# A change to a kernel

A Trainium2 kernel in raw Bass. Each change is traced through the code before it is run; then its result is given, and at the end why.

## The kernel

This version passes the check below. Parts that the changes do not touch are left out, as marked.

~~~python
import numpy as np
import concourse.bass as bass
from concourse import mybir
from contextlib import ExitStack
class Signal:
    def __init__(self, sem, per):
        self.sem, self.per = sem, per
    def at(self, batch, n):
        return batch * self.per + n
def build_sandwich(nc, X, Wq, bq, Wk, bk, Wv, bv, Wo, bo, rel_key, w_gate, w_up, w_down,
                   qW, qb, kW, kb, vW, vb, oW, ob, J, gate_w, w1, b1, w2, b2, out):
    f32, f32r, i32, u32 = mybir.dt.float32, mybir.dt.float32r, mybir.dt.int32, mybir.dt.uint32
    ALU = mybir.AluOpType
    ACT = mybir.ActivationFunctionType
    AXX = mybir.AxisListType.X
    B, S, E = X.shape
    P = 128
    T = S // P
    NREL, D = rel_key.shape
    H = E // D
    OCT = 2
    HO = H // OCT
    QB = 8
    QS = 2 * QB
    NST = S // QS
    SPT = P // QS
    BPT = P // QB
    RR = QB * D
    HID = w_gate.shape[0]
    FT = HID // P
    NF, NE, _ = w1.shape
    MF = NF // P
    GH = 4
    HG = H // GH
    GR = GH * D
    KC = S // P
    NCH = HG * KC * GH
    QD = E // 4
    SCALE = float(D) ** -0.5
    DEQ = 1.0 / 127.0
    LN_EPS, QN_EPS = 1e-5, 1e-6
    MASKED = -1e30
    TWO_PI = 2.0 * np.pi
    GELU_C, GELU_S = 0.044715, float(np.sqrt(2.0 / np.pi))
    NB = 4
    UP_BANKS, DOWN_BANKS = (0, 5), (6, 7)
    NUP = len(UP_BANKS)
    SLOTS = 2 * GH
    NT = (2 * S + NE * (P - 1)) // P
    ROWS = NT * P
    assert HO * D == RR == 64 and HO == QB and E == P
    AM, QV, QS_BANK, B7 = 4, 5, 6, 7
    FILLS = {"H": (2, 4, 6, 8, 10),
             "F": (0, 5, 7, 9, 11, 13, 15, 17, 19, 25, 27, 29, 31, 33, 35), "N": (0, 2, 7, 9, 14)}
    RANKED = 14
    LAST = B - 1
    BY_GELU = LAST - 1
    NX = NT + 4
    def plan(quat_first=False):
        SL = 2 * NST
        other = [[] for _ in range((B + 2) * SL)]
        def put(r, first, stage, b, n, every=1):
            if 0 <= b < B:
                for k in range(n):
                    other[r * SL + first + k * every].append((stage, b))
# ... lines 66 to 126 left out
    TURNS = {"H": (2,), "F": (5, 25), "N": (7,)}
    fill_no, turn_no, met, scattered_by = {}, {}, {}, {}
# ... lines 129 to 137 left out
    PREP = [("gate_up", 0), ("gate_up", 1), ("down", 2), ("small", None)]
    PREP += [(kind, e) for e in range(NE) for kind in ("w1", "w2")]
    NPREP = len(PREP)
    def take(stages, quat_first=False):
        begun = {}
        for stage, b in plan(quat_first):
            if stage in stages:
                if (stage, b) not in begun:
                    begun[stage, b] = stages[stage](b)
                next(begun[stage, b], None)
    ctx = ExitStack()
    with ctx:
        nc.disable_value_cache = True
        def sb(name, shape, dt=f32):
            return ctx.enter_context(nc.sbuf_tensor(name, shape, dt))
        def sem(name):
            return ctx.enter_context(nc.semaphore(name))
        ident = sb("ident", [P, P])
        ones = sb("ones", [1, P])
# ... lines 157 to 165 left out
        w_qkvo = sb("w_qkvo", [P, 4, P])
        q_bias = sb("q_bias", [P, 1])
        k_bias = sb("k_bias", [P, 1])
        v_bias = sb("v_bias", [P, 1])
# ... lines 170 to 175 left out
        o_bias = sb("o_bias", [1, P])
# ... lines 177 to 181 left out
        qbias_col = sb("qbias_col", [P, 3])
        j_sum = sb("j_sum", [1, 1])
        j_bias = sb("j_bias", [P, 1])
# ... lines 185 to 207 left out
        with ExitStack() as shared:
            b1_two = shared.enter_context(nc.sbuf_tensor("b1_two", [P, NE, P], f32r))
            b1_pick = shared.enter_context(nc.sbuf_tensor("b1_pick", [P, MF * P], f32r))
            b1_tile = shared.enter_context(nc.sbuf_tensor("b1_tile", [P, 4, P], f32r))
# ... lines 212 to 243 left out
        with ExitStack() as shared:
            k_parts = shared.enter_context(nc.sbuf_tensor("k_parts", [P, HG, S], f32r))
            q_heads = shared.enter_context(nc.sbuf_tensor("q_heads", [P, 2, GH, S], f32r))
# ... lines 247 to 252 left out
        def part(n):
            taken[0] += n
            return space[:, taken[0] - n:taken[0]]
# ... lines 256 to 270 left out
        k_dram, q_dram = [[nc.dram_tensor(f"{n}_parts_{b}", [H, 4, D, S], f32, kind="Internal").ap() for b in range(B)]
                          for n in "kq"]
        q_nat_dram = [nc.dram_tensor(f"q_by_token_{b}", [T, BPT, QB, OCT * D, HO], f32, kind="Internal").ap()
                      for b in range(B)]
        x_dram = [nc.dram_tensor(f"x_by_expert_{b}", [ROWS, P], f32, kind="Internal").ap() for b in range(LAST)]
        y_dram = [nc.dram_tensor(f"y_by_expert_{b}", [ROWS, P], f32, kind="Internal").ap() for b in range(LAST)]
# ... lines 277 to 288 left out
        before, all_ones = head_T[:, 0:P], head_T[:, P:2 * P]
# ... lines 290 to 292 left out
        both = head_T[:, o1:o1 + (T + 1) * NE].rearrange("p (t e) -> p t e", t=T + 1)
# ... lines 294 to 298 left out
        ps = ctx.enter_context(nc.psum_tensor("ps", [P, 8, 512], f32))
# ... lines 300 to 315 left out
        prep_ps = sem("prep_ps")
        prep_act, prep_dve = sem("prep_act"), sem("prep_dve")
        qb_ready = sem("qb_ready")
        signs_done = sem("signs_done")
        j_ready = sem("j_ready")
        bias_ps = sem("bias_ps")
        bias_ready = sem("bias_ready")
        pick_ready = sem("pick_ready")
        heads_zero = sem("heads_zero")
        b7_full = sem("b7_full")
        b7_free = sem("b7_free")
# ... lines 327 to 392 left out
        MATS = [qW, kW, vW, oW]
        QBIAS = [qb, kb, vb, ob]
        def quat_banks(b):
            return [QS_BANK] if b + 2 < B else [QS_BANK, 0]
        block = ctx.enter_context(nc.Block())
        @block.sync
        def _(sp):
# ... lines 400 to 422 left out
            def spread_k(b, hg):
                if b:
                    sp.wait_ge(s2_ready.sem, s2_ready.at(b - 1, (hg + 1) * GH * KC))
                sp.dma_start(k_parts[:, hg, :].bitcast(f32),
                             k_dram[b][hg * GH:(hg + 1) * GH].rearrange("g c d s -> (g c d) s")
                             ).then_inc(k_spread[hg].sem, 16)
            def spread_q(b, hg):
                if b * HG + hg >= 2:
                    sp.wait_ge(s2_ready.sem, s2_ready.at(b, (hg - 1) * GH * KC))
                for g in range(GH):
                    sp.dma_start(q_heads[g * GR:(g + 1) * GR, hg % 2, g, :].bitcast(f32),
                                 q_dram[b][hg * GH + g].rearrange("c d s -> (c d) s")).then_inc(q_spread[hg].sem, 16)
            def head(b):
                for _ in range(5):
                    yield
                sp.wait_ge(b7_free, fill_no["H", b, 4] + 1)
                sp.dma_start(q_nat_dram[b].rearrange("t n i e c -> (n i) t (e c)"), q_nat[:]).then_inc(q_nat_out.sem, 16)
                yield
            def relative(b):
                if b == 0:
                    sp.wait_ge(q_rel_zero, 1)
                sp.wait_ge(q_nat_out.sem, q_nat_out.at(b + 1, 0))
                for t in range(T):
                    if b * T + t >= 2:
                        sp.wait_ge(scores_ready.sem, scores_ready.at(b, SPT * (t - 1)))
                    for i in range(QB):
                        sp.dma_start(q_rel[i:P:QB, t % 2, :, i, :],
                                     q_nat_dram[b][t, :, i, :, :].rearrange("n e c -> e n c")).then_inc(q_rel_in[t % 2], 16)
                    yield
            def weights(b):
                sp.dma_start(w1_in, w1.rearrange("(m p) e d -> p m e d", p=P)).then_inc(ld_experts, 16)
                sp.dma_start(w2_in[:], w2).then_inc(ld_experts, 16)
                for m, w in enumerate(MATS):
                    for c in range(4):
                        rows = slice(c * QD, (c + 1) * QD)
                        for p0, n, by in ([(0, 4, 1)], [(0, 2, 2), (1, 2, 2)], [(0, 2, 1), (2, 2, 1)],
                                          [(i, 1, 1) for i in range(4)])[c]:
                            w0 = c ^ p0
                            sp.dma_start(w_quat[rows, m, p0:p0 + (n - 1) * by + 1:by, :],
                                         w[w0:w0 + (n - 1) * by + 1:by].rearrange("w d o -> d w o")
                                         ).then_inc(ld_quat, 16)
                for _ in range(45):
                    yield
                sp.wait_ge(heads_zero, 1)
                for b in range(LAST):
                    sp.dma_start(x_dram[b].rearrange("(p n) d -> p (n d)", p=P),
                                 q_heads[:].rearrange("p a g s -> p (a g s)")[:, 0:ROWS].bitcast(f32)
                                 ).then_inc(rows_zero, 16)
                yield
# ... lines 472 to 490 left out
            def quat(b):
                for hg in range(2, HG):
                    for _ in range(17 if hg == 2 else GH * KC):
                        yield
                    spread_q(b, hg)
                yield
            def by_expert(b):
                if b == 0:
                    sp.wait_ge(av_ps.sem, av_ps.at(B, 0))
                    for row in (0, GR):
                        sp.dma_start(b1_in2[row:row + MF], b1.rearrange("e (m f) -> m e f", m=MF)).then_inc(ld_b, 16)
                    sp.dma_start(b2_rep, b2.rearrange("(a e) d -> a e d", a=1).broadcast_to([P, NE, P])
                                 ).then_inc(ld_b, 16)
                sp.wait_ge(scattered.sem, scattered.at(b + 1, 0))
                def load(j):
                    if b * NT + j >= 3:
                        sp.wait_ge(xT_ps.sem, xT_ps.at(b, j - 2))
                    sp.dma_start(xg[:, j % 3, :], x_dram[b][j * P:(j + 1) * P, :]).then_inc(xg_in[j % 3], 16)
# ... lines 509 to 519 left out
            def store(b):
                sp.wait_ge(x_final.sem, b + 1)
                sp.dma_start(out[b].rearrange("(t p) e -> p t e", p=P), x_all[:, b, :, :]
                             ).then_inc(x_stored.sem, 16)
            def sums(b):
                for _ in range(T + 3):
                    yield
                store(b)
                yield
            def all_experts(b):
                for _ in range(NE):
                    yield
                store(b)
                yield
# ... lines 534 to 537 left out
        def _(pool):
            done = [0]
            def step(ins):
                done[0] += 1
                ins.then_inc(pool_step, 1)
                pool.wait_ge(pool_step, done[0])
            step(pool.memset(ident[:], 0.0))
            step(pool.affine_select(out=ident[:], in_=ident[:], compare_op=ALU.not_equal, fill=1.0,
                                    base=0, pattern=[[-1, P]], channel_multiplier=1))
            pool.memset(ones[:], 1.0).then_inc(consts_early, 1)
            step(pool.memset(eighth_mask[:], SCALE))
            for r in (0, RR):
# ... lines 550 to 580 left out
            def relative(b):
                for t in range(T):
                    pool.wait_ge(b7_free, fill_no["H", b, 6] + 1)
                    if b * T + t >= 2:
                        pool.wait_ge(scores_ready.sem, scores_ready.at(b, SPT * (t - 1)))
                    pool.tensor_tensor(
                        out=q_wide[:, t % 2, :, :, :],
                        in0=qT[:, t * P:(t + 1) * P].rearrange("p (n i) -> p n i", i=QB)
                        .unsqueeze(3).broadcast_to([P, BPT, QB, HO]),
                        in1=eighth_mask[:].unsqueeze(1).unsqueeze(1).broadcast_to([P, BPT, QB, HO]),
                        op=ALU.mult).then_inc(qwide_ready.sem, 1)
                    yield
            def attention(b):
                if b >= 1:
                    pool.wait_ge(pT_ps.sem, pT_ps.at(b, 0))
                pool.memset(probs[:, :, 0:P], 0.0).then_inc(probs_zero.sem, 1)
                pool.memset(probs[:, :, P:S], 0.0).then_inc(probs_zero.sem, 1)
                yield
            def weights(b):
                for _ in range(45):
                    yield
                pool.wait_ge(prep_dve, NPREP // 2)
                pool.wait_ge(prep_act, (NPREP + 1) // 2)
                pool.wait_ge(toep_dma, 16 * QB)
                pool.memset(q_heads[:].bitcast(f32), 0.0).then_inc(heads_zero, 1)
            def norm(b):
                for _ in range(2):
                    yield
                if b == 0:
                    pool.wait_ge(b7_free, fill_no["H", LAST, 10] + 1)
                    pool.memset(all_ones, 1.0)
                    step(pool.memset(before, 1.0))
# ... lines 613 to 661 left out
            def sums(b):
                for k in range(2):
                    pool.wait_ge(y_stored[k], 16 * (((b + 1) * NT + 1 - k) // 2))
                if b >= 2:
                    pool.wait_ge(x_final.sem, b - 1)
                for t in range(T):
                    for k in range(2):
                        pool.indirect_dma_start(
                            y_got[b % 2][:, t, k, :], None, y_dram[b],
                            bass.IndirectOffsetOnAxis(ap=row_no[:, b, t, k:k + 1], axis=0)
                        ).then_inc(y_gathered[b], 16)
                    yield
            take({"R": relative, "A": attention, "W": weights, "N": norm, "X": by_expert, "C": sums})
        def turned_bank(b, n, o):
            return (QV, QS_BANK)[o] if b == 1 else 2 * (n % 2) + o
        def copy_pT(eng, copy, o, done, b, n):
            eng.wait_ge(pT_ps.sem, pT_ps.at(b, OCT * n + o + 1))
            t, c = n // SPT, n // SPT + 1
            if n % SPT == 0 and b * T + t >= 1:
                eng.wait_ge(av_ps.sem, av_ps.at(b, t))
            copy(probsT[:, o, 0:c, :, (n % SPT) * QB:(n % SPT + 1) * QB].rearrange("p c (z h) i -> p (c z) h i", z=2),
                 ps[:, turned_bank(b, n, o), 0:c * P].rearrange("p (k i h) -> p k h i", i=QB, h=HO)
                 ).then_inc(done.sem, 1)
        def prep_copy(eng, copy, n, done):
            kind, a = PREP[n]
            eng.wait_ge(prep_ps, n + 1)
            bank = ps[:, QV + n % 2, :]
            if kind == "gate_up":
                last = copy((wgT, wuT)[a][:], bank[:, 0:HID])
            elif kind == "down":
                last = copy(wdT[:], bank[:, 0:FT * P].rearrange("p (f d) -> p f d", f=FT))
            elif kind == "small":
                copy(gateT[:], bank[:, 0:NE])
                last = copy(b1T[:], bank[:, NE:NE + MF * NE].rearrange("p (m e) -> p m e", m=MF))
            elif kind == "w1":
                last = copy(w1T[:, a, :], bank[:, :])
            else:
                last = copy(w2T[:, :, a, :], bank[:, :].rearrange("p (m d) -> p m d", m=MF))
            last.then_inc(done, 1)
        @block.scalar
        def _(act):
            def copy(o, i):
                return nc.scalar.activation(o, i, ACT.Copy)
            chain = [0]
            def step(ins):
                chain[0] += 1
                ins.then_inc(act_chain, 1)
                act.wait_ge(act_chain, chain[0])
# ... lines 710 to 714 left out
            for i in range(QB):
                if i == QB // 2:
                    act.wait_ge(j_ready, 1)
                    nc.scalar.activation(j_turn, j_row, ACT.Sin, accum_out=j_sum[:]).then_inc(j_ready, 1)
                    nc.scalar.preload_act_table_set("exp_and_others")
                c = S - QB - NREL + 1 + i
                act.dma_start(toep[i:P:QB, c:c + NREL], rel_rows[i:P:QB, :]).then_inc(toep_dma, 16)
            def full(stage, b, piece):
                act.wait_ge(b7_full, fill_no[stage, b, piece] + 1)
            bank7 = ps[:, B7, :]
            def head(b):
                for _ in range(3):
                    yield
                full("H", b, 2)
                copy(head_T[:], bank7).then_inc(b7_free, 1)
                yield
                yield
# ... lines 732 to 734 left out
                if b >= 1:
                    act.wait_ge(qwide_ready.sem, qwide_ready.at(b, 0))
                nc.scalar.activation(qT[:], bank7, ACT.Identity, bias=q_bias[:]).then_inc(b7_free, 1)
                yield
                yield
                full("H", b, 8)
                nc.scalar.activation(kT_two[:, b % 2, :], bank7, ACT.Identity, bias=k_bias[:])
                nc.scalar.activation(kT_far_two[:, b % 2, :], bank7, ACT.Identity, bias=far_bias[:]
                                     ).then_inc(b7_free, 1)
                yield
                yield
                full("H", b, 10)
                if b == 0:
                    act.wait_ge(consts_ready, 1)
                copy(v_two[:, b % 2, :, :, 0:D], bank7.rearrange("p (t h d) -> p t h d", t=T, d=D)
                     ).then_inc(b7_free, 1)
                yield
            def weights(b):
                for k in range(NPREP):
                    yield
                    if k % 2 == 0:
                        prep_copy(act, copy, k, prep_act)
                    yield
                yield
                act.wait_ge(bias_ps, 1)
                copy(qbias_col[:], ps[:, QV, 1:4])
                nc.scalar.mul(j_bias[:], ps[:, QV, 0:1], 0.1 / E).then_inc(bias_ready, 1)
                yield
            def attention(b):
                def exps(n):
                    act.wait_ge(max_ready.sem, max_ready.at(b, n + 1))
                    if n % SPT == 0:
                        act.wait_ge(probs_zero.sem, probs_zero.at(b, 1 if n == 0 else 2))
                    L = QS * (n + 1)
                    for o in range(OCT):
                        k = 2 * (n % 2) + o
                        if n >= 2:
                            act.wait_ge(pT_ps.sem, pT_ps.at(b, OCT * (n - 2) + o + 1))
                        nc.scalar.activation(probs[:, k, 0:L], ps[:, k, 0:L], ACT.Exp,
                                             bias=neg_max[:, n % 4, o:o + 1]).then_inc(exp_ready.sem, 1)
                exps(0)
                yield
                for n in range(NST):
                    yield
                    copy_pT(act, copy, 0, pT_first, b, n)
                    copy_pT(act, copy, 1, pT_second, b, n)
                    if n + 1 < NST:
                        exps(n + 1)
                    if n >= SPT and n % SPT == 2:
                        copy_attnT(b, n // SPT - 1)
                    yield
                for _ in range(5):
                    yield
                copy_attnT(b, T - 1)
                yield
            def copy_attnT(b, t):
                act.wait_ge(attnT_ps.sem, attnT_ps.at(b, t + 1))
                copy(attnT[:, t * P:(t + 1) * P].rearrange("p (n z i) -> p z n i", z=2, i=QB),
                     ps[:, AM, 0:P].rearrange("p (z n i) -> p z n i", z=2, i=QB)
                     ).then_inc(attnT_ready.sem, 1)
            def ffn(b):
                for _ in range(6):
                    yield
                full("F", b, 5)
                copy(xnT[:], bank7).then_inc(b7_free, 1)
                yield
                nc.scalar.preload_act_table_set("exp_and_others")
# ... lines 802 to 812 left out
                full("F", b, 25)
                copy(xnT[:], bank7).then_inc(b7_free, 1)
                yield
                nc.scalar.preload_act_table_set("natural_log_exp_and_others")
                for w in range(2):
# ... lines 818 to 822 left out
                    nc.scalar.activation(lin_sq, bank7, ACT.Square, bias=qbias_col[:, 1 - w:2 - w]
                                         ).then_inc(b7_free, 1)
                    yield
                    yield
                    full("F", b, 29 + 4 * w)
                    nc.scalar.activation(lin_sq, bank7, ACT.Ln, bias=eps_col[:]).then_inc(b7_free, 1)
                    act.wait_ge(b7_free, fill_no["F", b, 29 + 4 * w] + 1)
                    nc.scalar.activation(lin_sq, lin_sq, ACT.Exp, scale=-0.5).then_inc(qnorm_ready.sem, 1)
                    yield
                yield
                full("F", b, 35)
                copy(v2_two[:, b % 2, :, :, 0:D], bank7.rearrange("p (t h d) -> p t h d", t=T, d=D)
                     ).then_inc(b7_free, 1)
                yield
            def quat(b):
                banks = quat_banks(b)
                for i in range(NCH):
                    act.wait_ge(s2_ready.sem, s2_ready.at(b, i + 1))
                    if b * NCH + i >= SLOTS:
                        act.wait_ge(av2_ps.sem, av2_ps.at(b, i // GH - 1))
                    nc.scalar.activation(head_probs[:, i % SLOTS, :], ps[:, banks[i % len(banks)], :], ACT.Exp,
                                         bias=j_bias[:]).then_inc(e2_ready.sem, 1)
                    yield
            def norm(b):
                yield
                full("N", b, 0)
                copy(attnT2, bank7).then_inc(b7_free, 1)
                for _ in range(7):
                    yield
                full("N", b, 7)
                copy(xnT[:], bank7).then_inc(b7_free, 1)
                yield
                yield
# ... lines 856 to 899 left out
        def _(dve):
            chain = [0]
            def step(ins):
                chain[0] += 1
                ins.then_inc(dve_chain, 1)
                dve.wait_ge(dve_chain, chain[0])
            def full(stage, b, piece):
                dve.wait_ge(b7_full, fill_no[stage, b, piece] + 1)
            bank7 = ps[:, B7, :]
            def copy(o, i):
                return nc.vector.tensor_copy(o, i)
            nc.vector.memset(ps[:, AM, :], 0.0).then_inc(rep_ready, 1)
            dve.wait_ge(ld_attn, 9 * 16)
            copy(rel_first, rel_in[:, 0:1, :].broadcast_to([P, H, D])).then_inc(rep_ready, 1)
            for o in range(OCT):
                copy(rel_rep[:, :, o, :, :], rel_in[:].unsqueeze(3).broadcast_to([P, NREL // P, D, QB])
                     ).then_inc(rep_ready, 1)
            dve.wait_ge(rel_copied, 1)
            copy(toep[:, 0:NREL], rel_rows[:, 0:1].broadcast_to([P, NREL])).then_inc(toep_base, 1)
            copy(toep[:, NREL:S], rel_rows[:, NREL - 1:NREL].broadcast_to([P, S - NREL])).then_inc(toep_base, 1)
            BIG = 1.5 * 2.0 ** 23
            c1 = 6.28125
            c2 = float(np.float32(TWO_PI - c1))
            PI_IN = float(np.nextafter(np.float32(np.pi), np.float32(0)))
# ... lines 924 to 931 left out
            def carry_wait():
                return copy(spare[:, 0:1], ident[:, 0:1])
            def spread_of(src, mv):
                for t in range(T):
                    last = nc.vector.bn_stats(stats[:, t, :], src[:, t, :])
                step(last)
                carried = carry_wait()
                for t in range(T):
                    last = nc.vector.bn_aggr(mv[:, t, :], stats[:, t, :])
                step(last)
                return carried
# ... lines 943 to 959 left out
            def spread_xn(x, no):
                if no in scattered_by:
                    dve.wait_ge(scattered.sem, scattered.at(scattered_by[no], 0))
                for t in range(T):
                    nc.vector.tensor_scalar(xn[:, t, :], x[:, t, :], moments[:, t, 0:1], rstd[:, t:t + 1],
                                            ALU.subtract, ALU.mult).then_inc(xn_ready, 1)
            def add_normed(x, y, no, free):
# ... lines 967 to 976 left out
                if free:
                    carried.then_inc(b7_free, 1)
                yield
                root_of(moments, rstd[:])
# ... lines 981 to 986 left out
            def token_tiles(bank):
                return ps[:, bank, :].rearrange("p (t e) -> p t e", t=T)
            def head(b):
                dve.wait_ge(ld_x, 16 * (1 if b == 0 else B))
                spread_of(x_all[:, b, :, :], moments)
                yield
# ... lines 993 to 1004 left out
                nc.vector.scalar_tensor_tensor(
                    out=q_nat[:], in0=token_tiles(B7), scalar=SCALE, op0=ALU.mult, op1=ALU.add,
                    in1=q_bias_nat[:].rearrange("p o d c -> p (o d c)").unsqueeze(1).broadcast_to([P, T, P])
                    ).then_inc(b7_free, 1)
                yield
            SIGN = {0: "+---", 1: "+++-", 2: "+-++", 3: "++-+"}
            def weights(b):
                dve.wait_ge(ld_ffn, 3 * 16)
                nc.vector.tensor_scalar(wf_in, wi_in[:], DEQ, None, ALU.mult).then_inc(wf_ready, 1)
                for k in range(NPREP):
                    if k < 12:
                        w, part = k // 4 + 1, k % 4
                        src = qbias_in[:, :, 0, :] if w == 1 else qbias_row[:, :, part, :]
                        if part == 0 and w > 1:
                            dve.wait_ge(qb_ready, 4 * (w - 1))
                        nc.vector.tensor_tensor(out=qbias_row[:, :, part, :], in0=src, in1=qbias_in[:, :, w, :],
                                                op=ALU.add if SIGN[part][w] == "+" else ALU.subtract
                                                ).then_inc(qb_ready, 1)
                    elif k < 16:
                        if k == 12:
                            dve.wait_ge(ld_quat, 4 * 9 * 16)
                            dve.wait_ge(consts_ready, 1)
                        m = k - 12
                        nc.vector.tensor_tensor(out=w_quat[:, m, :, :], in0=w_quat[:, m, :, :],
                                                in1=signs[:].unsqueeze(2).broadcast_to([P, 4, QD]),
                                                op=ALU.mult).then_inc(signs_done, 1)
                    elif k == 16:
                        step(nc.vector.memset(xnT[:], 0.0))
                        step(nc.vector.memset(xnT[0:1, 0:P], 1.0))
                        step(nc.vector.memset(xnT[GR:GR + 1, 0:P], 1.0))
                        step(copy(bias_pick[:], xnT[:, 0:P]))
                        copy(bias_hl[:], xnT[:, P:3 * P].rearrange("p (a e) -> p a e", a=2)
                             ).then_inc(pick_ready, 1)
                        dve.wait_ge(pick_ready, 1)
                    yield
                    if k % 2:
                        prep_copy(dve, copy, k, prep_dve)
                    yield
                for _ in range(3):
                    yield
                dve.wait_ge(bias_ps, 2)
                both = ps[:, 6, 0:2 * P].rearrange("p (a e) -> p a e", a=2)
                step(copy(bias_hl[0:2 * GR, :, :], both[0:2 * GR, :, :]))
                nc.vector.tensor_tensor(out=bias_hl[GR:2 * GR, :, :], in0=both[GR:2 * GR, :, :],
                                        in1=bias_hl[GR:2 * GR, :, :].bitcast(f32), op=ALU.subtract
                                        ).then_inc(pick_ready, 1)
                yield
            def copy_outT(b, t):
                dve.wait_ge(av_ps.sem, av_ps.at(b, t + 1))
                copy(outT[:], ps[:, AM, :]).then_inc(outT_ready.sem, 1)
            def divide(bank, dst, slots):
                o = ps[:, bank, :].rearrange("p (k g r) -> p k g r", k=4, g=GH)
                step(nc.vector.reciprocal(slots, o[:, :, :, D]))
                return nc.vector.tensor_tensor(out=dst, in0=o[:, :, :, 0:D],
                                               in1=slots.unsqueeze(3).broadcast_to([P, 4, GH, D]), op=ALU.mult)
            def divide_tile(b, t):
                dve.wait_ge(turned_ps.sem, turned_ps.at(b, t + 1))
                divide(AM, attn[:].rearrange("p (k g d) -> p k g d", g=GH, d=D),
                       den[:].rearrange("p (k g) -> p k g", g=GH)).then_inc(attn_ready.sem, 1)
            def attention(b):
                def maxima(n):
                    dve.wait_ge(scores_ready.sem, scores_ready.at(b, n + 1))
                    if b * NST + n >= 4:
                        dve.wait_ge(exp_ready.sem, exp_ready.at(b, OCT * (n - 3)))
                    k = 2 * (n % 2)
                    nc.vector.tensor_reduce(neg_max[:, n % 4, :], ps[:, k:k + OCT, 0:QS * (n + 1)],
                                            axis=AXX, op=ALU.max, negate=True).then_inc(max_ready.sem, 1)
                maxima(0)
                yield
                for n in range(NST):
                    if n + 1 < NST:
                        maxima(n + 1)
                    yield
                    if n >= SPT and n % SPT == 0:
                        copy_outT(b, n // SPT - 1)
                    if n >= SPT and n % SPT == 1:
                        divide_tile(b, n // SPT - 1)
                    yield
                yield
                copy_outT(b, T - 1)
                yield
                yield
                divide_tile(b, T - 1)
                yield
            def ffn(b):
# ... lines 1090 to 1095 left out
                for f in range(FT):
                    yield
                    dve.wait_ge(ge_ready.sem, ge_ready.at(b, f + 1))
                    nc.vector.scalar_tensor_tensor(out=hid[:, f, :], in0=hid[:, f, :], scalar=1.0,
                                                   in1=bank7, op0=ALU.add, op1=ALU.mult).then_inc(b7_free, 1)
                    yield
                    yield
                    full("F", b, 9 + 4 * f)
                    nc.vector.scalar_tensor_tensor(out=hid[:, f, :], in0=hid[:, f, :], scalar=0.5,
                                                   in1=bank7, op0=ALU.mult, op1=ALU.mult).then_inc(b7_free, 1)
                    yield
                yield
# ... lines 1108 to 1125 left out
            def quat(b):
                for hg in range(HG):
                    for _ in range(18 if hg == 0 else 14):
                        yield
                    dve.wait_ge(av2_ps.sem, av2_ps.at(b, KC * (hg + 1)))
                    copy(outT2, ps[:, QV, :]).then_inc(outT2_ready.sem, 1)
                    yield
                    yield
# ... lines 1134 to 1138 left out
            def norm(b):
# ... lines 1140 to 1148 left out
                def per_token(a):
                    return a.broadcast_to([P, T, NE])
# ... lines 1151 to 1158 left out
                step(nc.vector.tensor_tensor(out=router[:], in0=router_e[:], in1=per_token(router_s[:, :, 0:1]),
                                             op=ALU.mult))
                carry_wait().then_inc(b7_free, 1)
                for t in range(T):
                    last = nc.vector.max(top8[:, t, :], router[:, t, :])
# ... lines 1164 to 1204 left out
                step(nc.vector.tensor_tensor(out=gates2[:], in0=gates2[:], in1=rank, op=ALU.mult))
                nc.vector.tensor_reduce(row_f[:, :, 0], gates[:], axis=AXX, op=ALU.add).then_inc(b7_free, 1)
                step(nc.vector.tensor_reduce(row_f[:, :, 1], gates2[:], axis=AXX, op=ALU.add))
                nc.vector.tensor_copy(row_no[:, b, :, :], row_f[:]).then_inc(rows_ready.sem, 1)
# ... lines 1209 to 1255 left out
            def finish(x, y, part_y):
                spread_of(y, moments)
                yield
                root_of(moments, rstd[:])
                for t in range(T):
                    last = nc.vector.tensor_scalar(part_y[:, t, :], y[:, t, :], moments[:, t, 0:1],
                                                   rstd[:, t:t + 1], ALU.subtract, ALU.mult)
                step(last)
                nc.vector.tensor_tensor(out=x, in0=x, in1=part_y, op=ALU.add).then_inc(x_final.sem, 1)
# ... lines 1265 to 1300 left out
        def _(pe):
# ... lines 1302 to 1305 left out
            def fill(stage, b, piece):
                if fill_no[stage, b, piece]:
                    pe.wait_ge(b7_free, fill_no[stage, b, piece])
            def turn(bank, no):
                for t in range(T):
                    pe.wait_ge(xn_ready, T * no + t + 1)
                    last = nc.tensor.transpose(ps[:, bank, t * P:(t + 1) * P], xn[:, t, :], ident[:])
                return last
            def project(bank, w, which, src):
                mm(ps[:, bank, :], bias_pick[:], bias_hl[:, which, :].unsqueeze(1).broadcast_to([P, T, P]),
                   start=True, stop=False, skip_group_check=True)
                for t in range(T):
                    last = mm(ps[:, bank, t * P:(t + 1) * P], src[:, t * P:(t + 1) * P], w,
                              start=False, stop=True, skip_group_check=True)
                return last
            pe.wait_ge(consts_early, 1)
            pe.wait_ge(rep_ready, 4)
            for c in range(NREL // P):
                mm(ps[:, 0, c * P:(c + 1) * P], rel_rep[:, c, :, :, :], ident[:], start=True, stop=True)
            mm(ps[:, 0, NREL:NREL + 1], rel_first, ident[:, 0:1], start=True, stop=True).then_inc(rel_ps, 1)
            def head(b):
                yield
                yield
                fill("H", b, 2)
                turn(B7, turn_no["H", b, 2]).then_inc(b7_full, 1)
                yield
                yield
                fill("H", b, 4)
                by_distance = w_qkvo[:, 0, :].rearrange("e (o c d) -> e o d c", o=OCT, d=D)
                for t in range(T):
                    last = mm(bank7[:, t * P:(t + 1) * P], head_T[:, t * P:(t + 1) * P], by_distance,
                              start=True, stop=True)
                last.then_inc(b7_full, 1)
                yield
                yield
                fill("H", b, 6)
                mm(bank7, w_qkvo[:, 0, :], head_T[:], start=True, stop=True).then_inc(b7_full, 1)
                yield
                yield
                fill("H", b, 8)
                mm(bank7, w_qkvo[:, 1, :], head_T[:], start=True, stop=True).then_inc(b7_full, 1)
                yield
                yield
                fill("H", b, 10)
                for t in range(T):
                    last = mm(bank7[:, t * P:(t + 1) * P], head_T[:, t * P:(t + 1) * P], w_qkvo[:, 2, :],
                              start=True, stop=True)
                last.then_inc(b7_full, 1)
                yield
            def weights(b):
                pe.wait_ge(wf_ready, 1)
                for k, (kind, a) in enumerate(PREP):
                    if kind == "small":
                        pe.wait_ge(ld_moe, 3 * 16)
                    if (kind, a) == ("w1", 0):
                        pe.wait_ge(ld_experts, 2 * 16)
                    if k >= 2:
                        pe.wait_ge((prep_act, prep_dve)[k % 2], k // 2)
                    bank = ps[:, QV + k % 2, :]
                    if kind in ("gate_up", "down"):
                        for f in range(FT):
                            last = nc.tensor.transpose(bank[:, f * P:(f + 1) * P],
                                                       wf_in[:, a, f * P:(f + 1) * P], ident[:])
                    elif kind == "small":
                        nc.tensor.transpose(bank[:, 0:NE], gate_in[:], ident[0:NE, 0:NE])
                        for m in range(MF):
                            last = nc.tensor.transpose(bank[:, NE * (m + 1):NE * (m + 2)],
                                                       b1_in[:, m * P:(m + 1) * P], ident[0:NE, 0:NE])
                    elif kind == "w1":
                        for m in range(MF):
                            last = nc.tensor.transpose(bank[:, m * P:(m + 1) * P], w1_in[:, m, a, :], ident[:])
                    else:
                        for m in range(MF):
                            last = nc.tensor.transpose(bank[:, m * P:(m + 1) * P],
                                                       w2_in[:, a, m * P:(m + 1) * P], ident[:])
                    last.then_inc(prep_ps, 1)
                    yield
                    yield
                pe.wait_ge(prep_act, NPREP // 2)
                pe.wait_ge(j_ready, 2)
                pe.wait_ge(qb_ready, 12)
                for m in range(3):
                    mm(ps[:, QV, 1 + m:2 + m], row[:, m, :], ones[:, 0:1], start=True, stop=True)
                mm(ps[:, QV, 0:1], ones[:], j_sum[:], start=True, stop=True).then_inc(bias_ps, 1)
                yield
                yield
                pe.wait_ge(prep_dve, NPREP // 2)
                pe.wait_ge(bias_ready, 1)
                pe.wait_ge(signs_done, 4)
                mm(ps[:, 6, 0:P], v_bias[:].broadcast_to([P, P]), w_qkvo[:, 3, :], start=True, stop=False)
                mm(ps[:, 6, 0:P], ones[:], o_bias[:], start=False, stop=True)
                mm(ps[:, 6, P:2 * P], qbias_col[:, 2:3].broadcast_to([P, P]), wq2[:, 3, :], start=True, stop=False)
                mm(ps[:, 6, P:2 * P], ones[:], row[:, 3, :], start=False, stop=True).then_inc(bias_ps, 1)
                yield
            octets = [(slice(o * RR, (o + 1) * RR), o) for o in range(OCT)]
            tiles = [(rows, o, z) for z in range(2) for rows, o in octets]
            def scores(b, n):
                t = n // SPT
                if n % SPT == 0:
                    pe.wait_ge(qwide_ready.sem, qwide_ready.at(b, t + 1))
                    pe.wait_ge(q_rel_in[t % 2], 16 * QB * (b * T // 2 + t // 2 + 1))
                if b * NST + n >= 2 and (b != 1 or n < 2):
                    pe.wait_ge(pT_first.sem, pT_first.at(b, n - 1))
                    pe.wait_ge(pT_second.sem, pT_second.at(b, n - 1))
                L = QS * (n + 1)
                kT, kT_far = kT_two[:, b % 2, :], kT_far_two[:, b % 2, :]
                blocks = [2 * (n % SPT) + z for z in range(2)]
                out_of = [ps[z * RR:(z + 1) * RR, 2 * (n % 2) + o, :] for _, o, z in tiles]
                ends = [L - QB * (1 - z) for z in range(2)]
                nears = [max(0, e - QB - NREL + 2) for e in ends]
                for (rows, o, z), bank in zip(tiles, out_of):
                    if nears[z]:
                        mm(bank[:, 0:nears[z]], q_wide[rows, t % 2, blocks[z], :, :], kT_far[rows, 0:nears[z]],
                           start=True, stop=True, skip_group_check=True)
# ... lines 1420 to 1425 left out
                       toep[rows, S - ends[z] + nears[z]:S], start=False, stop=False, skip_group_check=True)
                for (rows, o, z), bank in zip(tiles, out_of):
                    last = mm(bank[:, L - QS:L], ahead_pick[rows, z, :, :], ahead_mask[rows, :],
                              start=False, stop=True, skip_group_check=True)
                last.then_inc(scores_ready.sem, 1)
            def transpose_probs(b, n):
                for o in range(OCT):
                    k = 2 * (n % 2) + o
                    pe.wait_ge(exp_ready.sem, exp_ready.at(b, OCT * n + o + 1))
                    if b == 1 and n == 0:
                        pe.wait_ge(bias_ready, 1)
                        pe.wait_ge(pick_ready, 2)
                    if b == 1 and n:
                        done = (pT_first, pT_second)[o]
                        pe.wait_ge(done.sem, done.at(b, n))
                    for c in range(n // SPT + 1):
                        last = nc.tensor.transpose(ps[:, turned_bank(b, n, o), c * P:(c + 1) * P], probs[:, k, c * P:(c + 1) * P],
                                                   ident[:])
                    last.then_inc(pT_ps.sem, 1)
            def weigh_values(b, t):
                pe.wait_ge(pT_first.sem, pT_first.at(b, (t + 1) * SPT))
                pe.wait_ge(pT_second.sem, pT_second.at(b, (t + 1) * SPT))
                if b * T + t:
                    pe.wait_ge(attnT_ready.sem, attnT_ready.at(b, t))
                for k in range(HG):
# ... lines 1451 to 1457 left out
            def turn_out(bank, src):
                for k in range(4):
                    last = nc.tensor.transpose(ps[:, bank, k * P:(k + 1) * P], src[:, k * P:(k + 1) * P], ident[:])
                return last
            def attention(b):
                def turn_tile(t):
                    pe.wait_ge(outT_ready.sem, outT_ready.at(b, t + 1))
                    turn_out(AM, outT).then_inc(turned_ps.sem, 1)
                def attn_T(t):
                    pe.wait_ge(attn_ready.sem, attn_ready.at(b, t + 1))
                    nc.tensor.transpose(ps[:, AM, 0:P], attn[:], ident[:]).then_inc(attnT_ps.sem, 1)
                if b == 0:
                    pe.wait_ge(consts_ready, 1)
                    pe.wait_ge(toep_dma, 16 * QB)
                pe.wait_ge(b7_free, fill_no["H", b, 10] + 1)
                scores(b, 0)
                scores(b, 1)
                yield
                for n in range(NST):
                    t = n // SPT - 1
                    if t >= 0 and n % SPT == 0:
                        weigh_values(b, t)
                    transpose_probs(b, n)
                    if t >= 0:
                        if n % SPT == 1:
                            turn_tile(t)
                        if n % SPT == 2:
                            attn_T(t)
                    yield
                    if n + 2 < NST:
                        scores(b, n + 2)
                    yield
                weigh_values(b, T - 1)
                yield
                yield
                turn_tile(T - 1)
                yield
                yield
                attn_T(T - 1)
                yield
                yield
            def ffn(b):
                fill("F", b, 0)
                if b == 0:
                    pe.wait_ge(pick_ready, 2)
                    pe.wait_ge(prep_act, NPREP // 2)
                    pe.wait_ge(prep_dve, NPREP // 2)
                pe.wait_ge(attnT_ready.sem, attnT_ready.at(b, T))
                project(B7, w_qkvo[:, 3, :], 0, attnT).then_inc(b7_full, 1)
                for _ in range(5):
                    yield
                fill("F", b, 5)
                turn(B7, turn_no["F", b, 5]).then_inc(b7_full, 1)
                yield
                yield
# ... lines 1513 to 1528 left out
                fill("F", b, 25)
                turn(B7, turn_no["F", b, 25]).then_inc(b7_full, 1)
                yield
                yield
                for piece, w in ((27, 1), (31, 0)):
                    fill("F", b, piece)
                    mm(bank7, wq2[:, w, :], xnT[:], start=True, stop=True).then_inc(b7_full, 1)
                    yield
                    yield
# ... lines 1538 to 1547 left out
            def quat(b):
                banks = quat_banks(b)
                R = len(banks)
                pe.wait_ge(b7_free, fill_no["F", b, 35] + 1)
                if b >= 1:
                    pe.wait_ge(e2_ready.sem, e2_ready.at(b, 0))
# ... lines 1554 to 1556 left out
                for i in range(NCH + 5):
# ... lines 1558 to 1568 left out
                    if i >= 19 and (i - 19) % (KC * GH) == 0:
                        pe.wait_ge(outT2_ready.sem, outT2_ready.at(b, (i - 19) // (KC * GH) + 1))
                        turn_out(QV, outT2).then_inc(turned2_ps.sem, 1)
                    yield
            def values(b, j):
                hg, kc = j // KC, j % KC
                pe.wait_ge(e2_ready.sem, e2_ready.at(b, GH * (j + 1)))
                if kc == 0 and b + hg:
                    pe.wait_ge(attn2_ready.sem, attn2_ready.at(b, hg))
                for g in range(GH):
                    last = mm(ps[32 * g:32 * g + D + 1, QV, :], v2_two[:, b % 2, kc, hg * GH + g, :],
                              head_probs[:, (GH * j + g) % SLOTS, :], start=(kc == 0), stop=(kc == KC - 1))
                last.then_inc(av2_ps.sem, 1)
            def norm(b):
# ... lines 1583 to 1589 left out
                fill("N", b, 2)
                project(B7, wq2[:, 3, :], 1, attnT2).then_inc(b7_full, 1)
                for _ in range(5):
                    yield
                fill("N", b, 7)
                turn(B7, turn_no["N", b, 7]).then_inc(b7_full, 1)
                yield
                yield
# ... lines 1598 to 1653 left out
                def up(e):
                    for m in range(MF):
                        n = e * MF + m
                        if n >= NUP:
                            pe.wait_ge(moe_h_ready.sem, n - NUP + 1)
                        mm(ps[:, UP_BANKS[n % NUP], :], w1T[:, e, m * P:(m + 1) * P], xnT[:], start=True, stop=True
                           ).then_inc(moe_h_ps.sem, 1)
                def down(e):
                    pe.wait_ge(moe_h_ready.sem, (e + 1) * MF)
                    if e == 1:
                        pe.wait_ge(acc_ready.sem, 1)
                    if e >= 2:
                        pe.wait_ge(moe_y_used.sem, e - 1)
                    for t in range(T):
                        for m in range(MF):
                            last = mm(ps[:, DOWN_BANKS[e % 2], t * P:(t + 1) * P],
                                      moe_h[:, e % 2, m, t * P:(t + 1) * P], w2T[:, m, e, :],
                                      start=(m == 0), stop=(m == MF - 1))
                    last.then_inc(moe_y_ps.sem, 1)
# ... lines 1673 to 1693 left out
_INS = ['L0_attn_x', 'L0_attn_Wq', 'L0_attn_bq', 'L0_attn_Wk', 'L0_attn_bk', 'L0_attn_Wv', 'L0_attn_bv',
# ... lines 1695 to 1697 left out
def kernel(**inputs):
# ... lines 1699 to 1704 left out
    for name in _INS:
        a = _np.ascontiguousarray(inputs[name])
        arrays[f"in_{name}_dram"] = a
        args.append(nc.dram_tensor(f"in_{name}_dram", a.shape, _mybir.dt.from_np(a.dtype), kind="ExternalInput").ap())
    shape = _np.shape(inputs['L0_attn_x'])
    o = nc.dram_tensor("out_dram", shape, _mybir.dt.float32, kind="ExternalOutput").ap()
# ... lines 1711 to 1714 left out
~~~

## The check

Each version is built for the chip and then run in the instruction-level simulator with its race detector on. The run must end, and the outputs must be finite and agree with the reference within bounds. A version can fail by a data race, a semaphore race, a deadlock, NaN or inf, wrong values, a read of memory that it has not written, or a refusal by the build. The simulator fills memory that was never written with NaN and refuses most reads of bytes that still belong to an earlier tile. The race detector takes semaphore waits and drains, with what follows from them, as order. Queue order serves between TensorE's matmuls and transposes, except in the row-tile case below; on another engine it does not order a compute instruction's write after an earlier compute instruction's read, whatever the distance. It also counts as data races, when nothing orders them, two engines on one PSUM bank and 32-partition quadrant, reads included; two matmuls from different row tiles of one tiling mode into one bank and quadrant; and two Pool instructions in which different Q7 cores both read or both write the same 16 partitions, the cores being counted from each operand's start partition. A wait on an engine's compute instruction covers its earlier compute instructions. Most reads of SBUF or PSUM bytes last written under another tensor's name are refused, padding included.

## Change 1, to the kernel above

~~~diff
--- before.py
+++ after.py
@@ -673,7 +673,7 @@
                     yield
             take({"R": relative, "A": attention, "W": weights, "N": norm, "X": by_expert, "C": sums})
         def turned_bank(b, n, o):
-            return (QV, QS_BANK)[o] if b == 1 else 2 * (n % 2) + o
+            return (QV, QS_BANK)[o] if b < 2 else 2 * (n % 2) + o
         def copy_pT(eng, copy, o, done, b, n):
             eng.wait_ge(pT_ps.sem, pT_ps.at(b, OCT * n + o + 1))
             t, c = n // SPT, n // SPT + 1
@@ -685,7 +685,7 @@
         def prep_copy(eng, copy, n, done):
             kind, a = PREP[n]
             eng.wait_ge(prep_ps, n + 1)
-            bank = ps[:, QV + n % 2, :]
+            bank = ps[:, B7, :]
             if kind == "gate_up":
                 last = copy((wgT, wuT)[a][:], bank[:, 0:HID])
             elif kind == "down":
@@ -757,8 +757,8 @@
                     yield
                 yield
                 act.wait_ge(bias_ps, 1)
-                copy(qbias_col[:], ps[:, QV, 1:4])
-                nc.scalar.mul(j_bias[:], ps[:, QV, 0:1], 0.1 / E).then_inc(bias_ready, 1)
+                copy(qbias_col[:], bank7[:, 1:4])
+                nc.scalar.mul(j_bias[:], bank7[:, 0:1], 0.1 / E).then_inc(bias_ready, 1)
                 yield
             def attention(b):
                 def exps(n):
@@ -1043,7 +1043,7 @@
                 for _ in range(3):
                     yield
                 dve.wait_ge(bias_ps, 2)
-                both = ps[:, 6, 0:2 * P].rearrange("p (a e) -> p a e", a=2)
+                both = bank7[:, 0:2 * P].rearrange("p (a e) -> p a e", a=2)
                 step(copy(bias_hl[0:2 * GR, :, :], both[0:2 * GR, :, :]))
                 nc.vector.tensor_tensor(out=bias_hl[GR:2 * GR, :, :], in0=both[GR:2 * GR, :, :],
                                         in1=bias_hl[GR:2 * GR, :, :].bitcast(f32), op=ALU.subtract
@@ -1327,6 +1327,8 @@
                 yield
                 yield
                 fill("H", b, 2)
+                if b == 1:
+                    pe.wait_ge(pick_ready, 2)
                 turn(B7, turn_no["H", b, 2]).then_inc(b7_full, 1)
                 yield
                 yield
@@ -1354,14 +1356,15 @@
                 yield
             def weights(b):
                 pe.wait_ge(wf_ready, 1)
+                pe.wait_ge(b7_free, fill_no["H", b, 10] + 1)
                 for k, (kind, a) in enumerate(PREP):
                     if kind == "small":
                         pe.wait_ge(ld_moe, 3 * 16)
                     if (kind, a) == ("w1", 0):
                         pe.wait_ge(ld_experts, 2 * 16)
-                    if k >= 2:
-                        pe.wait_ge((prep_act, prep_dve)[k % 2], k // 2)
-                    bank = ps[:, QV + k % 2, :]
+                    if k:
+                        pe.wait_ge((prep_dve, prep_act)[k % 2], (k + 1) // 2)
+                    bank = bank7
                     if kind in ("gate_up", "down"):
                         for f in range(FT):
                             last = nc.tensor.transpose(bank[:, f * P:(f + 1) * P],
@@ -1382,20 +1385,20 @@
                     yield
                     yield
                 pe.wait_ge(prep_act, NPREP // 2)
+                pe.wait_ge(prep_dve, NPREP // 2)
                 pe.wait_ge(j_ready, 2)
                 pe.wait_ge(qb_ready, 12)
                 for m in range(3):
-                    mm(ps[:, QV, 1 + m:2 + m], row[:, m, :], ones[:, 0:1], start=True, stop=True)
-                mm(ps[:, QV, 0:1], ones[:], j_sum[:], start=True, stop=True).then_inc(bias_ps, 1)
-                yield
-                yield
-                pe.wait_ge(prep_dve, NPREP // 2)
+                    mm(bank7[:, 1 + m:2 + m], row[:, m, :], ones[:, 0:1], start=True, stop=True)
+                mm(bank7[:, 0:1], ones[:], j_sum[:], start=True, stop=True).then_inc(bias_ps, 1)
+                yield
+                yield
                 pe.wait_ge(bias_ready, 1)
                 pe.wait_ge(signs_done, 4)
-                mm(ps[:, 6, 0:P], v_bias[:].broadcast_to([P, P]), w_qkvo[:, 3, :], start=True, stop=False)
-                mm(ps[:, 6, 0:P], ones[:], o_bias[:], start=False, stop=True)
-                mm(ps[:, 6, P:2 * P], qbias_col[:, 2:3].broadcast_to([P, P]), wq2[:, 3, :], start=True, stop=False)
-                mm(ps[:, 6, P:2 * P], ones[:], row[:, 3, :], start=False, stop=True).then_inc(bias_ps, 1)
+                mm(bank7[:, 0:P], v_bias[:].broadcast_to([P, P]), w_qkvo[:, 3, :], start=True, stop=False)
+                mm(bank7[:, 0:P], ones[:], o_bias[:], start=False, stop=True)
+                mm(bank7[:, P:2 * P], qbias_col[:, 2:3].broadcast_to([P, P]), wq2[:, 3, :], start=True, stop=False)
+                mm(bank7[:, P:2 * P], ones[:], row[:, 3, :], start=False, stop=True).then_inc(bias_ps, 1)
                 yield
             octets = [(slice(o * RR, (o + 1) * RR), o) for o in range(OCT)]
             tiles = [(rows, o, z) for z in range(2) for rows, o in octets]
@@ -1404,7 +1407,7 @@
                 if n % SPT == 0:
                     pe.wait_ge(qwide_ready.sem, qwide_ready.at(b, t + 1))
                     pe.wait_ge(q_rel_in[t % 2], 16 * QB * (b * T // 2 + t // 2 + 1))
-                if b * NST + n >= 2 and (b != 1 or n < 2):
+                if b >= 2:
                     pe.wait_ge(pT_first.sem, pT_first.at(b, n - 1))
                     pe.wait_ge(pT_second.sem, pT_second.at(b, n - 1))
                 L = QS * (n + 1)
@@ -1435,7 +1438,7 @@
                     if b == 1 and n == 0:
                         pe.wait_ge(bias_ready, 1)
                         pe.wait_ge(pick_ready, 2)
-                    if b == 1 and n:
+                    if b < 2 and b * NST + n:
                         done = (pT_first, pT_second)[o]
                         pe.wait_ge(done.sem, done.at(b, n))
                     for c in range(n // SPT + 1):
~~~

### Trace

1. The hunks in order.
- `turned_bank`: batch 0's transposed probabilities move from score banks `2*(n%2)+o` to banks 5 and 6.
- `prep_copy`: reads bank 7 instead of 5 or 6.
- ACT `weights`: `qbias_col` and `j_bias` come from bank 7.
- DVE `weights`: `both` is in bank 7.
- PE `head`: batch 1 waits `pick_ready` 2 before its piece 2.
- PE `weights`: new wait on `b7_free`, single-buffered waits for each k, everything in bank 7, and the `prep_dve` wait moves up.
- `scores`: the pT waits remain only for b >= 2.
- `transpose_probs`: pT waits now serve batches 0 and 1, except (0,0).

2. Sizes. The bank views hold T*P = 512 columns, so T = 4, S = 512, NST = 32 and SPT = 8. `other` has SL = 2*NST = 64 slots per round. NE is not printed. The DVE branch `k == 16` needs NPREP = 4 + 2*NE > 16, and the `range(45)` of Pool fits NE = 8 and NPREP = 20. That value is used for the hand runs.

3. Does single buffering in bank 7 order every refill after the copy before it? Copies are ACT for even k and DVE for odd k. The new line is `pe.wait_ge((prep_dve, prep_act)[k % 2], (k + 1) // 2)`.
- k=1: `prep_act` >= 1, which is copy 0.
- k=2: `prep_dve` >= 1, copy 1.
- k=10: `prep_dve` >= 5, odd copies 1 to 9.
- k=19: `prep_act` >= 10, even copies 0 to 18.
Each wait names exactly the latest reader. That reader waited `prep_ps` n+1, so the chain alternates strictly and ACT and DVE are never on bank 7 together. For "small", the increment sits on the second copy and covers the earlier one on that engine.

4. Can these waits form a cycle with the yields? PE fills k in step 2k of its generator. ACT and DVE both yield once before copying, so copy k falls in step 2k+1, and PE's k+1 in step 2k+2. Every dependence points backward in the common plan. After the loop PE is at step 40 and waits for 10 and 10; copies 18 and 19 were at steps 37 and 39. The ACT bias copy is at step 41, PE's second group at step 42, and DVE's `bias_ps` 2 wait at step 43. No cycle appears inside `weights`.

5. The bias values. PE writes columns 1 to 3 and 0 of bank 7 after both prep counts, so copy 19 is finished. ACT reads `bank7[:, 1:4]` and `bank7[:, 0:1]`, then increments `bias_ready`; PE waits `bias_ready` 1 before overwriting columns 0:128. The second group is start, accumulate, then a new start on columns 128:256. The Trainium skill's PSUM page says a first matmul clears the bits of the whole bank, not its data. Columns 0:128 are already closed when that happens, so their sums stay. `both` takes 0:2P in the same layout as before.

6. First entry into bank 7. PE waits `b7_free` to `fill_no["H", 0, 10] + 1`, which is the ACT `v_two` copy that ends head(0). Earlier fills of that head were each freed before the next by `fill`. Could PE block before it has issued head(0) piece 10? The placement lines in `plan` are left out. Attention(0) starts with the same wait, so head(0) precedes attention in PE's stream; whether it also precedes `weights` is not printed. No printed line puts `weights` ahead, and nothing here establishes a cycle.

7. Leaving bank 7. The prep work does not increment `b7_free`, so the fill numbers stay the same. Which fill follows? Head(1) piece 2 now waits `pick_ready` 2. The first unit comes from the zeroing branch at k == 16, and the second from the DVE `tensor_tensor` that reads `both` last. The earlier `step(copy(...))` on `both` is covered by its own wait. Ffn(0) piece 0 already waits `pick_ready` 2. Either possible successor is guarded, and later fills follow in PE order.

8. Does the head(1) wait precede PE's own second bias group? That would be a hang. The group is at weights step 42 and DVE finishes at step 43, inside a 64-slot round. Head(1) must finish before attention(1), about 11 slots, which leaves room after step 43. The exact slot in `plan` is left out, so this is a residual risk and not a finding.

9. Scores without pT waits. For b < 2 `scores(b, n+2)` overwrites banks `2*(n%2)+o`. Readers there are the DVE `tensor_reduce` of n and the ACT exp of n. PE issues `transpose_probs(b, n)` before it, with `exp_ready.at(b, OCT*n + o + 1)` for both o. The exp waited `max_ready` n+1, so DVE's read is covered transitively. At n=0, PE waits exp 1 and 2, then scores(0,2) takes banks 0 and 1. At n=15 the counts are 31 and 32, then scores(0,17) takes banks 2 and 3. The last call is scores(0,31), after transposes of 29.

10. The batch seam. scores(1,0) and scores(1,1) no longer wait for copies (0,30) and (0,31). Those copies now read banks 5 and 6. Banks 0 to 3 were last read by the exps of (0,30) and (0,31); transposes of 31 are at attention step 63 and waited 64 exps. With batches 64 slots apart, scores(1,0) comes after them in PE's stream. The round length is printed, the placement of attention is not.

11. Banks 5 and 6 in batch 0. transposes(0,0) has no predecessor now that prep has left. At (0,1), `done.at(0,1)` = 1 means copy (0,0) of that o is done. At (0,16) the wait is 16, at (0,31) it is 31, and (1,0) now waits 32 through `b * NST + n`. That last one guards the copy of (0,31) from being overwritten. ACT makes copy n in step 2n+2, while PE asks for it in step 2n+3. It also asked for exp n+1, which ACT issues after copy n in the same step, so the new wait adds no cycle.

12. Batch 2 returns to score banks. scores(2,0) waits pT 63 and scores(2,1) waits 64; with `turned_bank` unchanged for b >= 2 this is the same protocol. Quat(0) uses banks 5 and 6 as before, following batch 1's use of them; batch 0's copies are finished by the 32 count at (1,0).

13. SBUF effects of the removed score waits. `q_wide` and `q_rel` are released by `scores_ready`. `probs` slots are released by `pT_ps` inside `exps`. `probsT` is guarded by `av_ps`. `kT_two[:, 0]` is rewritten by ACT in head(2), after ACT has passed exps(0,31), which followed `scores_ready` 32. None relied on the pT wait in `scores`.

14. Names and legality. `bank7` is defined in ACT and DVE and was already used by PE's `head`; `prep_copy` uses `ps[:, B7, :]`. Only TensorE, ScalarE and VectorE touch the bank, and all outputs stay within 512 columns. No SBUF is added.

15. Weighing. No race or wrong value follows from the printed lines. The riskiest new access is head(1)'s turn into bank 7 after the bias read; `pe.wait_ge(pick_ready, 2)` closes the race, and only an unprinted slot order could make it hang. The forecast is a pass.

Verdict before the run: it passes the check (chance of passing: 82 in 100).

### Result

The version passed the check. It also gave the right result on a Trainium2 chip.

## Why change 1 passed

A near version failed with a data race:

~~~text
PsumBankConflict: PSUM bank conflict (core 0): PE WRITE(ps) and the earlier DVE READ(ps) both use PSUM bank 7, partitions 0-31, and nothing orders them: the earlier instruction is DVE instruction #96 and engine PE is only synchronized with DVE instructions through #94.
Prior Instruction I-5367 : DVE TensorCopy wait:S[prep_ps]>=20 out=[dt.float32@w2T_set+896:[[4096, 128], [1024, 4], [1, 128]]] in=[dt.float32@ps_set+3584:[[4096, 128], [1, 512]]]  update:S[prep_dve]++1
[cut]
~~~

From that version to this one:

~~~diff
--- before.py
+++ after.py
@@ -1357,4 +1357,5 @@
             def weights(b):
                 pe.wait_ge(wf_ready, 1)
+                pe.wait_ge(b7_free, fill_no["H", b, 10] + 1)
                 for k, (kind, a) in enumerate(PREP):
                     if kind == "small":
@@ -1385,4 +1386,5 @@
                     yield
                 pe.wait_ge(prep_act, NPREP // 2)
+                pe.wait_ge(prep_dve, NPREP // 2)
                 pe.wait_ge(j_ready, 2)
                 pe.wait_ge(qb_ready, 12)
@@ -1392,5 +1394,4 @@
                 yield
                 yield
-                pe.wait_ge(prep_dve, NPREP // 2)
                 pe.wait_ge(bias_ready, 1)
                 pe.wait_ge(signs_done, 4)
~~~

The weak spot is the move from the last weight copy to the bias matmuls. In `weights`, copy k = 19 is DVE's, and it now reads bank 7. PE then writes `bank7[:, 1 + m:2 + m]` into the same bank. The added `pe.wait_ge(prep_dve, NPREP // 2)` asks for 10, which is reached only when copy 19 has finished.

The near version had that wait after the first bias group. There PE had waited `prep_dve` only to 9, at k = 18, which covers copy 17; k = 19 and the line after the loop wait on `prep_act`. The message's earlier instruction waits `prep_ps` >= 20, writes `w2T` and increments `prep_dve`, so it is copy 19. PE was synchronized with DVE only through #94, while the read is #96; the message does not say which instruction #94 is. The PE write is not named; it is likely the first bias matmul.

In the kernel before the change this group wrote `QV`, bank 5, while copy 19 read bank 6, so the later wait was enough. The deciding rule is the check's and the PSUM page's: two engines may not use one bank and quadrant at once, whatever the columns. That page also says hardware does not arbitrate such a collision.

The trace in hindsight. The forecast was right. Step 5 decided it: the bias group comes "after both prep counts, so copy 19 is finished". Step 3 supports it, since the loop's own waits reach only `prep_dve` 9 and `prep_act` 10. 

Step 2's value of 20 for NPREP was an inference; the message confirms it: `prep_ps` >= 20 shows at least 20 pieces, and the step of 1024 = NE * 128 in the `w2T` output gives NE = 8, so NPREP = 4 + 2*8 = 20. Steps 6, 8, 10 and 12 rested partly on slot placement in `plan`, which is left out; the pass settles for the simulator that no hang or race arises there. Step 15 named head(1)'s turn as the riskiest access, whereas the run that failed did so at the bias group. What happens without `pick_ready` 2 in head(1) was not run.

To carry over. When work that alternated between two PSUM banks is folded into one, check each first write after the loop against the last reader on every engine, because a wait placed for the other bank may now come too late.
